# Expert-output scatter of the routed FFN: completion counting split by tile parity, with ordering between neighbouring tiles decided by expert ownership

A Trainium2 kernel in raw Bass, reviewed for correctness before it was run.

## The reference

~~~python
import numpy as np
import jax
import jax.numpy as jnp
def _softmax(x, axis=-1):
    return jax.nn.softmax(x, axis=axis)
def _gelu(x):
    return jax.nn.gelu(x, approximate=True)
def _silu(x):
    return jax.nn.silu(x)
def _sigmoid(x):
    return jax.nn.sigmoid(x)
def _layernorm(x, axis=-1, eps=1e-05):
    m = jnp.mean(x, axis=axis, keepdims=True)
    v = jnp.var(x, axis=axis, keepdims=True)
    return (x - m) / jnp.sqrt(v + eps)
def _scatter_add(tgt, idx, src, axis=0):
    return tgt.at[idx].add(src)
def _segment_sum(src, seg, n):
    return jax.ops.segment_sum(src, seg, n)
kernel_name = 'mk_gnn_ffn_d1_gnn_r32_0107b0'
def setup_inputs(seed: int=0):
    np.random.seed(seed)
    _w = jnp.asarray
    def _rec_inputs():
        import jax
        import jax.numpy as jnp
        _gk = jax.random.key(seed)
        x = -8.776e-05 + 1 * jax.random.normal(jax.random.fold_in(_gk, 1), (625, 256), jnp.float32)
        src = jax.random.randint(jax.random.fold_in(_gk, 2), (20000,), 0, 625, jnp.int32)
        dst = jnp.minimum((625 * jax.random.uniform(jax.random.fold_in(_gk, 3), (20000,)) ** 2.0).astype(jnp.int32), 19999)
        _o = jnp.argsort(dst, stable=True)
        src = src[_o]
        dst = dst[_o]
        return (x, src, dst)
    x, src, dst = _rec_inputs()
    def _L0_gnn_setup():
        import jax, jax.numpy as jnp
        import numpy as np
        N = 625
        E = 10000
        DIN = 256
        DOUT = 256
        L = 3
        def _edge_conv(x, src, dst, W, b):
            xi = x[dst]
            xj = x[src]
            m = jnp.concatenate([xi, xj - xi], axis=-1) @ W + b
            s = jax.ops.segment_sum(m, dst, num_segments=N)
            cnt = jax.ops.segment_sum(jnp.ones((dst.shape[0],), m.dtype), dst, num_segments=N)
            return s / jnp.maximum(cnt, 1.0)[:, None]
        key = jax.random.key(seed)
        ks = jax.random.split(key, 4 + 2 * L)
        x = jax.random.normal(ks[0], (N, DIN), dtype=jnp.float32)
        edge_index = jax.random.randint(ks[1], (2, E), 0, N, dtype=jnp.int64)
        scale = 0.05
        inp = {'x': x, 'edge_index': edge_index}
        din = DIN
        for l in range(L):
            inp[f'W{l}'] = jax.random.normal(ks[2 + l], (2 * din, DOUT), dtype=jnp.float32) * scale
            inp[f'b{l}'] = jnp.zeros((DOUT,), dtype=jnp.float32)
            din = DOUT
        cat_dim = DIN + L * DOUT
        inp['Wf'] = jax.random.normal(ks[2 + L], (cat_dim, DOUT), dtype=jnp.float32) * scale
        inp['bf'] = jnp.zeros((DOUT,), dtype=jnp.float32)
        return inp
    _L0_gnn_all = _L0_gnn_setup()
    _L0_gnn_in = {k: v for k, v in _L0_gnn_all.items() if k in ('W0', 'b0', 'W1', 'b1', 'W2', 'b2', 'Wf', 'bf')}
    del _L0_gnn_all
    def _L0_ffn_setup():
        import jax, jax.numpy as jnp
        import numpy as np
        B, S, D, E, H, K = (4, 128, 256, 8, 512, 2)
        key = jax.random.key(seed)
        ks = jax.random.split(key, 6)
        x = jax.random.normal(ks[0], (B, S, D), jnp.float32)
        Wg = jax.random.normal(ks[1], (D, E), jnp.float32) * 0.02
        bg = jnp.zeros((E,), jnp.float32)
        W1 = jax.random.normal(ks[2], (E, D, H), jnp.float32) * 0.02
        b1 = jnp.zeros((E, H), jnp.float32)
        W2 = jax.random.normal(ks[3], (E, H, D), jnp.float32) * 0.02
        b2 = jnp.zeros((E, D), jnp.float32)
        return {'x': x, 'Wg': Wg, 'bg': bg, 'W1': W1, 'b1': b1, 'W2': W2, 'b2': b2}
    _L0_ffn_all = _L0_ffn_setup()
    _L0_ffn_in = {k: v for k, v in _L0_ffn_all.items() if k in ('Wg', 'bg', 'W1', 'b1', 'W2', 'b2')}
    del _L0_ffn_all
    return {'x': x, 'src': src, 'dst': dst, 'L0_gnn_W0': _L0_gnn_in['W0'], 'L0_gnn_b0': _L0_gnn_in['b0'], 'L0_gnn_W1': _L0_gnn_in['W1'], 'L0_gnn_b1': _L0_gnn_in['b1'], 'L0_gnn_W2': _L0_gnn_in['W2'], 'L0_gnn_b2': _L0_gnn_in['b2'], 'L0_gnn_Wf': _L0_gnn_in['Wf'], 'L0_gnn_bf': _L0_gnn_in['bf'], 'L0_ffn_Wg': _L0_ffn_in['Wg'], 'L0_ffn_bg': _L0_ffn_in['bg'], 'L0_ffn_W1': _L0_ffn_in['W1'], 'L0_ffn_b1': _L0_ffn_in['b1'], 'L0_ffn_W2': _L0_ffn_in['W2'], 'L0_ffn_b2': _L0_ffn_in['b2']}
def reference(x, src, dst, L0_gnn_W0, L0_gnn_b0, L0_gnn_W1, L0_gnn_b1, L0_gnn_W2, L0_gnn_b2, L0_gnn_Wf, L0_gnn_bf, L0_ffn_Wg, L0_ffn_bg, L0_ffn_W1, L0_ffn_b1, L0_ffn_W2, L0_ffn_b2):
    import jax
    import jax.numpy as jnp
    def _L0_gnn_ref(x, edge_index, W0, b0, W1, b1, W2, b2, Wf, bf):
        import jax, jax.numpy as jnp
        import numpy as np
        N = 625
        E = 10000
        DIN = 256
        DOUT = 256
        L = 3
        def _edge_conv(x, src, dst, W, b):
            xi = x[dst]
            xj = x[src]
            m = jnp.concatenate([xi, xj - xi], axis=-1) @ W + b
            s = jax.ops.segment_sum(m, dst, num_segments=N)
            cnt = jax.ops.segment_sum(jnp.ones((dst.shape[0],), m.dtype), dst, num_segments=N)
            return s / jnp.maximum(cnt, 1.0)[:, None]
        src, dst = (edge_index[0], edge_index[1])
        xs = [x]
        h = x
        for W, b in ((W0, b0), (W1, b1), (W2, b2)):
            h = jax.nn.relu(_edge_conv(h, src, dst, W, b))
            xs.append(h)
        cat = jnp.concatenate(xs, axis=-1)
        return cat @ Wf + bf
    def _L0_ffn_ref(x, Wg, bg, W1, b1, W2, b2):
        import jax, jax.numpy as jnp
        import numpy as np
        B, S, D, E, H, K = (4, 128, 256, 8, 512, 2)
        Bv, Sv, Dv = x.shape
        gate_scores = x @ Wg + bg
        _, idx = jax.lax.top_k(gate_scores, K)
        mask = jax.nn.one_hot(idx, E, dtype=x.dtype).sum(axis=-2)
        xf = x.reshape(-1, Dv)
        mf = mask.reshape(-1, E)
        h = jax.nn.gelu(jnp.einsum('td,edh->teh', xf, W1) + b1[None], approximate=False)
        y = jnp.einsum('teh,ehd->ted', h, W2) + b2[None]
        out = jnp.einsum('ted,te->td', y, mf)
        return out.reshape(Bv, Sv, Dv)
    edge_index = jnp.stack([src, dst])
    x = x + _L0_gnn_ref(_layernorm(x, axis=-1), edge_index, L0_gnn_W0, L0_gnn_b0, L0_gnn_W1, L0_gnn_b1, L0_gnn_W2, L0_gnn_b2, L0_gnn_Wf, L0_gnn_bf)
    x = x + _L0_ffn_ref(_layernorm(x, axis=-1)[None], L0_ffn_Wg, L0_ffn_bg, L0_ffn_W1, L0_ffn_b1, L0_ffn_W2, L0_ffn_b2)[0]
    return x
_drawn_inputs = setup_inputs
def setup_inputs(seed=0):
    import zlib
    import numpy as np
    out = dict(_drawn_inputs(seed))
    spreads = {'L0_gnn_b0': (0.0, 0.1),
     'L0_gnn_b1': (0.0, 0.1),
     'L0_gnn_b2': (0.0, 0.1),
     'L0_gnn_bf': (0.0, 0.1),
     'L0_ffn_bg': (0.0, 0.1),
     'L0_ffn_b1': (0.0, 0.346),
     'L0_ffn_b2': (0.0, 0.1)}
    factors = {}
    for name, (base, spread) in spreads.items():
        noise = np.random.default_rng([zlib.crc32(name.encode()), seed]).standard_normal(out[name].shape)
        drawn = base * np.exp(spread * noise) if base else spread * noise
        out[name] = jnp.asarray(drawn.astype(out[name].dtype))
    for name, factor in factors.items():
        out[name] = (out[name] * factor).astype(out[name].dtype)
    return out
~~~

## The kernel before

This version passed the check below.

Parts that the change does not touch are left out, as marked.

~~~python
import concourse.bass as bass
from concourse import mybir
from contextlib import ExitStack
import numpy as np
NODES = 625
EDGES = 20000
D = 256
LEVELS = 3
EXPERTS = 8
HID = 512
EPS = 1e-5
P = 128
NT = -(-NODES // P)
NPAD = NT * P
LAST = NODES - (NT - 1) * P
KC = D // P
HC = HID // P
EP = 125
ET = EDGES // EP
EH = 2
EQ = ET // EH
assert EP * ET == EDGES and EQ * EH == ET and EQ <= P
CT = 4
UNITS = ET // CT
UNROLL = 8
RING = 4
TURNS = UNITS // UNROLL
PANES = 4
TURN_W = (9, 10, 13, 17, 19)
CHUNKS = UNROLL + 2 * (UNITS - UNROLL)
KSLOT = NT * max(TURN_W) * CT
SPLIT = 3 * P
SPLIT_CHUNK = UNROLL + 2 * (UNITS - 2 * UNROLL)
# ... lines 34 to 42 left out
WD = 36
GRING = 2
AW = NPAD + WD
MAX_PASSES = -(-NODES // WD)
LOW = 32
KEY = 1024
assert 2 * CT * EP < 4096
assert GRING * NT * WD * CT <= RING * KSLOT
WARM_GATE, WARM_ROUTE, WARM_GATHER = 6, 22, 14
ROUND = float(2 ** 30)
NOT_PICKED = 4096.0
MAX_TILES = (2 * NODES + EXPERTS * (P - 1)) // P
MAX_PAIRS = MAX_TILES // 2
SLOT_TILES = 2 * (MAX_PAIRS + 2)
SPARE = NODES
FIXED = -(-2 * NODES // P)
AHEAD = 5
assert FIXED % 4 == 2 and SPARE + P <= NPAD + P
def build(nc, x, src, dst, W, B, Wf, bf, Wg, bg, W1, b1, W2, b2, out):
    f32, f32r = mybir.dt.float32, mybir.dt.float32r
    bf16, i32, i16, u32 = mybir.dt.bfloat16, mybir.dt.int32, mybir.dt.int16, mybir.dt.uint32
    ALU = mybir.AluOpType
    ACT = mybir.ActivationFunctionType
    AX = mybir.AxisListType
    ds = bass.ds
    ctx = ExitStack()
    with ctx:
        def sb(name, shape, dt, scope=ctx):
            return scope.enter_context(nc.sbuf_tensor(name, shape, dt))
        def sem(name):
            return ctx.enter_context(nc.semaphore(name))
# ... lines 74 to 91 left out
        x2_rows = nc.dram_tensor("x2_rows", (NPAD + P, D), f32, kind="Internal").ap()
# ... lines 93 to 122 left out
        src_nat = sb("src_nat", [EQ, EH, EP], i32, gnn)
        dst_nat = sb("dst_nat", [EQ, EH, EP], i32, gnn)
        hi_nat = sb("hi_nat", [EQ, EH, EP], i32, gnn)
        lo_nat = sb("lo_nat", [EQ, EH, EP], i32, gnn)
        edge_nat = sb("edge_nat", [EQ, 2, EH, EP], f32, gnn)
        edge_key = sb("edge_key", [EP, ET], f32, gnn)
# ... lines 129 to 131 left out
        span_bc = sb("span_bc", [P, 2, CHUNKS], f32, gnn)
        base_i = sb("base_i", [1, CHUNKS], i32, gnn)
        limit = sb("limit", [1, CHUNKS], f32, gnn)
        base_floor = sb("base_floor", [1, CHUNKS], f32, gnn)
        over = sb("over", [1, CHUNKS], f32, gnn)
        flags = sb("flags", [1, 2 * CHUNKS], f32, gnn)
        meta = sb("meta", [1, 1], f32, gnn)
        meta_i = sb("meta_i", [1, 1], i32, gnn)
        edge_turn = sb("edge_turn", [EP, 2, UNROLL * CT], i16, gnn)
        steps = sb("steps", [1, MAX_PASSES], f32, gnn)
        passes_i = sb("passes_i", [1, 1], i32, gnn)
        gnn.close()
        ffn = ExitStack()
# ... lines 145 to 163 left out
        slot_1 = sb("slot_1", [P, 2, NT], f32, ffn)
        slot_i = sb("slot_i", [P, 2, NT], i32, ffn)
        tile_pos_i = sb("tile_pos_i", [P, 2, 2, NT], i32, ffn)
        tile_pos = sb("tile_pos", [P, 2, 2, NT], bf16, ffn)
        place_0 = sb("place_0", [P, NT], f32, ffn)
        place_1 = sb("place_1", [P, NT], f32, ffn)
        from_1 = sb("from_1", [P, 2, NT], f32, ffn)
        in_1 = sb("in_1", [P, 2, NT], f32, ffn)
        in_tile = sb("in_tile", [P, 2, SLOT_TILES, NT], bf16, ffn)
        tile_start = sb("tile_start", [1, SLOT_TILES], f32, ffn)
        tile_no = sb("tile_no", [P, SLOT_TILES], bf16, ffn)
        row_part = sb("row_part", [P, 2, NT], bf16, ffn)
        iota_pos = sb("iota_pos", [P, P, 2 * NT], bf16, ffn)
        hot_place = sb("hot_place", [P, P, 2 * NT], bf16, ffn)
        row_in_tile = sb("row_in_tile", [P, 2, 2, SLOT_TILES, NT], bf16, ffn)
        spare_row = sb("spare_row", [P, 1], f32, ffn)
        unused = sb("unused", [P, SLOT_TILES], f32, ffn)
        row_high = sb("row_high", [P, SLOT_TILES], f32, ffn)
        row_1 = sb("row_1", [P, SLOT_TILES], f32, ffn)
        row_of = sb("row_of", [P, SLOT_TILES], i32, ffn)
        past = sb("past", [1, SLOT_TILES, EXPERTS], f32, ffn)
        owner = sb("owner", [1, SLOT_TILES + 1], f32, ffn)
        owner_i = sb("owner_i", [1, SLOT_TILES + 1], i32, ffn)
        pairs_i = sb("pairs_i", [1, 2], i32, ffn)
        iota_p = sb("iota_p", [P, P], f32, ffn)
        hot_slot = sb("hot_slot", [P, 2, NT, P], f32, ffn)
        x2_f = sb("x2_f", [P, NT, D], f32, ffn)
        xg = sb("xg", [P, FIXED + 2, D], f32, ffn)
        row_put = sb("row_put", [P, 2], i32, ffn)
        row_get = sb("row_get", [P, 2], i32, ffn)
        xt = sb("xt", [P, KC, 2 * P], f32, ffn)
        h_pre = sb("h_pre", [P, 2, HID], f32, ffn)
        h_act = sb("h_act", [P, 2, HID], f32, ffn)
        h_t = sb("h_t", [P, HC, P], f32, ffn)
        warm = sb("warm", [P, NT], f32, ffn)
        y_sb = sb("y_sb", [P, 4, D], f32, ffn)
        ffn.close()
        bank = [ctx.enter_context(nc.psum_tensor(f"bank{i}", [P, 512], f32)) for i in range(2)]
        cnt_ps = ctx.enter_context(nc.psum_tensor("cnt_ps", [P, 1024], f32))
        bank += [cnt_ps[:, 0:512], cnt_ps[:, 512:1024]]
        bank += [ctx.enter_context(nc.psum_tensor("bank4", [P, 512], f32))]
        g_ps = [ctx.enter_context(nc.psum_tensor(f"g_ps{i}", [P, 512], f32)) for i in range(3)]
        def g_tile(t):
# ... lines 207 to 278 left out
        ys_ready = sem("ys_ready")
        z_done = sem("z_done")
        g_done = sem("g_done")
        x1_ready = sem("x1_ready")
        sum_ps = sem("sum_ps")
        xc_t_ps = sem("xc_t_ps")
        xc_t_ready = sem("xc_t_ready")
        score_ps = sem("score_ps")
        both_ready = sem("both_ready")
        prefix_ps = sem("prefix_ps")
        hot_ready = sem("hot_ready")
        gathered = sem("gathered")
        x2_f_done = sem("x2_f_done")
        x2_stored = sem("x2_stored")
        get_taken = sem("get_taken")
        put_taken = sem("put_taken")
        x_got = [sem(f"x_got{b}") for b in range(FIXED + 2)]
        x_t_done = sem("x_t_done")
        scattered = sem("scattered")
        xt_ready = sem("xt_ready")
        up_done = sem("up_done")
        pre_ready = sem("pre_ready")
        act_ready = sem("act_ready")
        t_done = sem("t_done")
        h_t_ready = sem("h_t_ready")
        down_done = sem("down_done")
        y_ready = sem("y_ready")
        experts_ready = sem("experts_ready")
        row_pairs_ready = sem("row_pairs_ready")
        row_ps = sem("row_ps")
        rows_ready = sem("rows_ready")
        pool_turn = sem("pool_turn")
        x1_stored = sem("x1_stored")
        all_scattered = sem("all_scattered")
        block = ctx.enter_context(nc.Block())
        x_rows = x[0:(NT - 1) * P, :].rearrange("(t p) d -> p t d", p=P)
        HALVES = [(0, 3 * P), (3 * P, NPAD)]
        Z_OUT = [(h, c) for h in range(2) for c in range(KC)]
# ... lines 317 to 327 left out
        def ys_bank(l, t):
            return bank[(4, 2, 3, 2, 3)[t] if l == 0 else (4, 2, 3)[t % 3]][:, 0:D]
        COLS = [slice(0, SPLIT), slice(SPLIT, NPAD)]
        def gather_ps(h):
            return (bank[0], g_ps[1])[h][:, 0:D].rearrange("p (k s) -> p k s", k=KC)
        def pairs(eng):
            return eng.value_load(pairs_i[0:1, 0:1], min_val=1, max_val=MAX_PAIRS - FIXED // 2)
        def odd_tile(eng):
            return eng.value_load(pairs_i[0:1, 1:2], min_val=0, max_val=1)
        def experts_of(kind, a, b):
            _, ids = nc.values_load_multi_w_load_instructions(
                owner_i[0:1, a:b], engines=(kind,), min_val=0, max_val=EXPERTS - 1,
                skip_runtime_bounds_check_because="a count of at most EXPERTS, cut to EXPERTS - 1 just above")
            return ids
        def xc_bank(t):
            return (bank[0], bank[1], g_ps[0], g_ps[1], bank[0])[t][:, 0:D]
        def up_bank(s):
            return (bank[1], g_ps[0])[s % 2]
        def expert_of(eng, s):
            return eng.value_load(owner_i[0:1, ds(s, 1)], min_val=0, max_val=EXPERTS - 1)
        def pane(k):
            return (bank[0], bank[1], g_ps[1], g_ps[2])[k % PANES][:, 0:NT * TURN_W[turn_of_chunk(k)]]
        def hot_keys(u, n=1):
            w, r = TURN_W[u // UNROLL], u % RING
            slots = hot_key[:].rearrange("p (r f) -> p r f", r=RING)
            return slots[:, r:r + n, 0:NT * w * CT].rearrange("p r (w i) -> p r w i", i=CT)
        def turn_keys(g):
            o = NT * sum(TURN_W[:g]) * CT
            return key_tables[:, o:o + NT * TURN_W[g] * CT].rearrange("p (n w i) -> p n w i", n=NT, i=CT)
        iota_key = key_tables[:, 0:NT * WD * CT].rearrange("p (f i) -> p f i", i=CT)
        gen_span = diag[:, 0:2, 0:UNITS]
        gen_width, gen_base_i = over[:, 0:UNITS], base_i[:, 0:UNITS]
        needed, widest, passes = flags[:, 0:MAX_PASSES], flags[:, CHUNKS:CHUNKS + 1], meta[:]
        def gen_keys():
            return hot_key[:, 0:GRING * NT * WD * CT].rearrange("p (r w i) -> p r w i", r=GRING, i=CT)
        def gen_pane(c):
            return bank[c % 2][:, 0:NT * WD].rearrange("p (n w) -> p n w", n=NT)
        def pass_count(eng):
            return eng.value_load(passes_i[0:1, 0:1], min_val=1, max_val=MAX_PASSES)
        def general(eng):
            return eng.value_load(meta_i[0:1, 0:1], min_val=0, max_val=1)
        def gen_start(eng, c):
            return eng.value_load(gen_base_i[0:1, ds(c, 1)], min_val=0, max_val=NPAD)
        def edge_cols(a):
            return bank[3 + a][0:EP, 0:ET].rearrange("p (j q) -> p q j", j=EH)
# ... lines 373 to 375 left out
        def _(sp):
# ... lines 377 to 405 left out
                    sp.wait_ge(consts, 9)
                    for e in range(EXPERTS):
                        sp.dma_start(b1_bc[:, e, :], b1[e].partition_broadcast(P)).then_inc(b1_in, 16)
                    sp.dma_start(b2_bc[:], b2.rearrange("e d -> (e d)").partition_broadcast(P)
                                 .rearrange("p (e d) -> p e d", e=EXPERTS)).then_inc(b2_in, 16)
            sp.wait_ge(x1_ready, NT)
            sp.dma_start(out[0:(NT - 1) * P, :].rearrange("(t p) d -> p t d", p=P), x1_sb[:, 0:NT - 1, :])\
                .then_inc(x1_stored, 16)
            sp.dma_start(out[(NT - 1) * P:NODES, :], x1_sb[0:LAST, NT - 1, :]).then_inc(x1_stored, 16)
            sp.dma_start(out[SPARE:, :], x1_sb[:, 0, :]).then_inc(x1_stored, 16)
            sp.wait_ge(x2_f_done, NT)
            sp.dma_start(x2_rows[0:NPAD, :].rearrange("(t p) d -> p t d", p=P), x2_f[:]).then_inc(x2_stored, 16)
            sp.dma_start(x2_rows[NPAD:, :], x2_f[:, 0, :]).then_inc(x2_stored, 16)
            sp.wait_ge(experts_ready, 2)
            more = pairs(sp)
            is_odd = odd_tile(sp)
            for h in range(2):
                sp.wait_ge(x_got[h], more * 16 + 16)
            sp.wait_ge(scattered, more * 32 + is_odd * 16 + FIXED * 16)
            sp.sem_inc(all_scattered, 1)
        @block.gpsimd
        def _(pool):
            n = [0]
            def chain(ins):
                n[0] += 1
                ins.then_inc(pool_chain, 1)
                pool.wait_ge(pool_chain, n[0])
            pool.memset(x_sb[:, NT - 1, :], 0.0).then_inc(x_zeroed, 1)
            chain(pool.memset(ident[:], 0.0))
            pool.affine_select(out=ident[:], in_=ident[:], compare_op=ALU.not_equal, fill=1.0, base=0,
                               pattern=[[-1, P]], channel_multiplier=1).then_inc(consts, 1)
            pool.iota(count_lo[:], pattern=[[1, P]], base=0, channel_multiplier=0,
                      allow_small_or_imprecise_dtypes=True).then_inc(consts, 1)
            pool.iota(count_key[:], pattern=[[KEY, NT], [1, max(TURN_W)]], base=0, channel_multiplier=0,
                      allow_small_or_imprecise_dtypes=True).then_inc(consts, 1)
            pool.memset(ones_sq[:].bitcast(f32), 1.0).then_inc(consts, 1)
            pool.memset(b_rows[:], 0.0).then_inc(b_zeroed, 1)
# ... lines 443 to 447 left out
            pool.memset(ones_bf[:], 1.0).then_inc(consts, 1)
            pool.iota(steps[:], pattern=[[WD, MAX_PASSES]], base=0, channel_multiplier=0,
                      allow_small_or_imprecise_dtypes=True).then_inc(consts, 1)
            pool.memset(a_f[:], 0.0).then_inc(a_zeroed, 1)
            chain(pool.memset(tri_bf[:], 0.0))
            pool.affine_select(out=tri_bf[:], in_=tri_bf[:], compare_op=ALU.is_ge, fill=1.0, base=0,
                               pattern=[[-1, P]], channel_multiplier=1).then_inc(consts, 1)
            pool.wait_ge(consts, 1)
            chain(pool.tensor_tensor(row_mask[:], ident[:, 0:LEVELS + 1], ident[:, LOW:LOW + LEVELS + 1], ALU.add))
            pool.tensor_copy(row_pick[:], row_mask[:, LEVELS:].broadcast_to((P, P))).then_inc(b_ready, 1)
            pool.wait_ge(var_ready, 1)
            pool.wait_ge(rstd_rough, 1)
            chain(pool.tensor_tensor(newton[:], rstd[:], rstd[:], ALU.mult))
            chain(pool.tensor_tensor(newton[:], newton[:], var_eps[:], ALU.mult))
            chain(pool.tensor_scalar(newton[:], newton[:], -0.5, 1.5, ALU.mult, ALU.add))
            chain(pool.tensor_tensor(rstd[:], rstd[:], newton[:], ALU.mult))
            chain(pool.tensor_tensor(shift[:], mv[:, :, 0], rstd[:], ALU.mult))
            pool.tensor_scalar(shift[:], shift[:], -1.0, None, ALU.mult).then_inc(rstd_ready, 1)
            pool.wait_ge(small_in, 16 * 2 * (LEVELS + 1))
            chain(pool.tensor_copy(b_split[:], b_rows[:]))
# ... lines 468 to 470 left out
            for l in range(1, LEVELS):
                pool.tensor_tensor(b_level[:, l - 1, :], b_split[:].bitcast(f32),
                                   row_mask[:, l:l + 1].broadcast_to((P, D)), ALU.mult).then_inc(b_ready, 1)
            def split_weights(l):
                r = l % 2
# ... lines 476 to 501 left out
            pool.tensor_scalar(flags[:, 2 * CHUNKS - 2:], lo[:, SPLIT_CHUNK:SPLIT_CHUNK + 2], -1.0,
                               float(SPLIT - 1), ALU.mult, ALU.add).then_inc(flagged, 1)
            pool.wait_ge(a_added, 2 * NT)
            pool.iota(iota_key.rearrange("p (n w) i -> p n w i", n=NT),
                      pattern=[[KEY, NT], [1, WD], [0, CT]], base=0, channel_multiplier=0,
                      allow_small_or_imprecise_dtypes=True).then_inc(consts, 1)
            split_weights(1)
            for l in range(2, LEVELS + 1):
                split_weights(l)
            pool.wait_ge(x1_ready, NT)
            small = dict(allow_small_or_imprecise_dtypes=True)
            pool.iota(iota_e[:], pattern=[[0, NT], [1, EXPERTS]], base=0, channel_multiplier=0, **small)\
                .then_inc(ffn_consts, 1)
            pool.memset(round_off[:], -ROUND).then_inc(ffn_consts, 1)
            pool.memset(slot_end[:], 0.0).then_inc(ffn_consts, 1)
            pool.wait_ge(ffn_consts, 3)
            pool.affine_select(out=iota_e[:], in_=iota_e[:], compare_op=ALU.is_ge, fill=-1.0, base=NODES - 1,
                               pattern=[[-P, NT], [0, EXPERTS]], channel_multiplier=-1).then_inc(ffn_consts, 1)
            pool.iota(iota_p[:], pattern=[[1, P]], base=1, channel_multiplier=0, **small).then_inc(ffn_consts, 1)
            pool.iota(tile_start[:], pattern=[[P, SLOT_TILES]], base=0, channel_multiplier=0, **small)\
                .then_inc(ffn_consts, 1)
            pool.iota(tile_no[:], pattern=[[1, SLOT_TILES]], base=1, channel_multiplier=0, **small).then_inc(ffn_consts, 1)
            pool.iota(row_part[:, 0, :], pattern=[[1, NT]], base=0, channel_multiplier=0, **small).then_inc(ffn_consts, 1)
            pool.iota(row_part[:, 1, :], pattern=[[0, NT]], base=1, channel_multiplier=1, **small).then_inc(ffn_consts, 1)
            pool.iota(spare_row[:], pattern=[[0, 1]], base=SPARE + 1, channel_multiplier=1, **small).then_inc(ffn_consts, 1)
            pool.iota(iota_pos[:], pattern=[[1, P], [0, 2 * NT]], base=0, channel_multiplier=0, **small)\
                .then_inc(ffn_consts, 1)
            pool.wait_ge(rows_ready, 1)
            pool.wait_ge(x2_stored, 32)
            def gather(b, rows):
                pool.indirect_dma_start(
                    out=xg[:, b, :], out_offset=None, in_=x2_rows,
                    in_offset=bass.IndirectOffsetOnAxis(ap=rows, axis=0)).then_inc(x_got[b], 16)
            def scatter(b, rows):
                pool.indirect_dma_start(
                    out=out, out_offset=bass.IndirectOffsetOnAxis(ap=rows, axis=0),
                    in_=y_sb[:, b, :], in_offset=None, compute_op=ALU.add).then_inc(scattered, 16)
            for s in range(2, AHEAD):
                gather(s, row_of[:, s:s + 1])
            pool.wait_ge(x1_stored, 48)
            for s in range(FIXED):
                if s:
                    pool.wait_ge(scattered, s * 16)
                pool.wait_ge(y_ready, s + 1)
                scatter(s % 4, row_of[:, s:s + 1])
                if AHEAD + s < FIXED + 4:
                    gather((AHEAD + s) % (FIXED + 2), row_of[:, AHEAD + s:AHEAD + s + 1])
            more = pairs(pool)
            is_odd = odd_tile(pool)
            def next_put(s, h):
                pool.tensor_copy(row_put[:, h:h + 1], row_of[:, ds(s, 1)]).then_inc(put_taken, 1)
            def late_scatter(s, h, n_late):
                pool.wait_ge(put_taken, n_late)
                pool.wait_ge(y_ready, s + 1)
                pool.wait_ge(scattered, s * 16)
                pool.sem_inc(pool_turn, 1)
                scatter(2 + h, row_put[:, h:h + 1])
            pool.tensor_copy(row_put[:, 0:1], row_of[:, FIXED:FIXED + 1]).then_inc(put_taken, 1)
            with pool.Fori(0, more) as p:
                for h in range(2):
                    s = p * 2 + (FIXED + h)
                    late_scatter(s, h, p * 2 + (h + 1))
                    next_put(s + 1, 1 - h)
                    pool.wait_ge(x_t_done, s + 1)
                    pool.tensor_copy(row_get[:, h:h + 1], row_of[:, ds(s + 4, 1)]).then_inc(get_taken, 1)
                    pool.wait_ge(get_taken, p * 2 + (h + 1))
                    pool.sem_inc(pool_turn, 1)
                    gather(h, row_get[:, h:h + 1])
            with pool.If(is_odd > 0):
                late_scatter(more * 2 + FIXED, 0, more * 2 + 1)
        @block.scalar
        def _(act):
            act.wait_ge(consts, 1)
            act.activation(std[:], ident[:, 0:NT], ACT.Sqrt)
            act.activation(a_hi[:, 2:, :], ident[:, 0:1].unsqueeze(2).broadcast_to((P, NT - 2, AW)), ACT.Copy,
                           scale=0.0).then_inc(a_zeroed, 1)
            def key_table(g):
                w = TURN_W[g]
                act.copy(turn_keys(g), count_key[:, :, 0:w].unsqueeze(3).broadcast_to((P, NT, w, CT)))\
                    .then_inc(tables, 1)
            act.wait_ge(consts, 2)
            act.copy(iota_lo[:], count_lo[:].unsqueeze(2).broadcast_to((P, P, CT))).then_inc(tables, 1)
            act.wait_ge(edge_lo_done, 1)
            act.copy(edge_nat[:, 0, :, :], lo_nat[:]).then_inc(edge_nat_done, 1)
            act.wait_ge(consts, 3)
            key_table(0)
            act.wait_ge(edge_t_done, 1)
            act.copy(edge_rel[:, 0, :].rearrange("p (q j) -> p q j", j=EH), edge_cols(0)).then_inc(edge_col_done, 1)
# ... lines 590 to 592 left out
            def chunk_starts(a):
                _, starts = nc.values_load_multi_w_load_instructions(
                    base_i[0:1, a:a + 8], engines=(mybir.EngineType.Activation,), min_val=0, max_val=NODES - 1,
                    skip_runtime_bounds_check_because="the least of a chunk's node numbers, which are below NODES")
                return starts
            def write_pair(g, a, starts):
                for k in (a, a + 1):
                    act.wait_ge(pane_done, k + 1)
                    if k >= 2:
                        act.wait_ge(a_written, k - 1)
                    act.copy((a_hi, a_f)[k % 2][:, :, ds(starts[k - a], TURN_W[g])],
                             pane(k).rearrange("p (n w) -> p n w", n=NT)).then_inc(a_written, 1)
            def write_chunks(g, a, b):
# ... lines 606 to 681 left out
            own0_out(3)
            def gen_write_turn(turn, g):
                for c in range(UNROLL):
                    start = gen_start(act, g * UNROLL + c)
                    act.wait_ge(gen_written, turn * UNROLL + (c + 2))
                    act.wait_ge(gen_done, turn * UNROLL + (c + 1))
                    act.copy(a_f[:, :, ds(start, WD)], gen_pane(c)).then_inc(gen_written, 1)
            act.wait_ge(meta_ready, 1)
            with act.If(general(act) > 0):
# ... lines 691 to 759 left out
        def _(dve):
# ... lines 761 to 828 left out
            chain(last)
            dve.tensor_scalar(var_eps[:], mv[:, :, 1], EPS, None, ALU.add).then_inc(var_ready, 1)
            dve.wait_ge(tables, 3)
            dve.wait_ge(edge_col_done, 3)
# ... lines 833 to 861 left out
            chain(dve.tensor_reduce(meta[:], flags[:], AX.X, ALU.max))
            dve.tensor_scalar(meta_i[:], meta[:], 0.0, None, ALU.is_ge).then_inc(meta_ready, 1)
            def ys_lower(l, t):
                dve.wait_ge(ys_hi_done, l * NT + t + 1)
# ... lines 866 to 892 left out
            def gen_windows():
# ... lines 894 to 896 left out
                dve.tensor_copy(gen_base_i, gen_span[0:1, 0, :]).then_inc(gen_base, 1)
            def gen_hot_turn(turn, g):
                dve.tensor_copy(edge_turn[:], edge_rel[:, :, ds(g * (UNROLL * CT), UNROLL * CT)])\
                    .then_inc(gen_turn, 1)
                dve.wait_ge(gen_turn, turn + 1)
                for c in range(0, UNROLL, GRING):
                    dve.wait_ge(gen_free, turn * UNROLL + (c + GRING))
                    pair = edge_turn[:, :, c * CT:(c + GRING) * CT].rearrange("p a (c i) -> p a c i", i=CT)
                    dve.tensor_tensor(hot_lo[:, 0:GRING, :, :],
                                      iota_lo[0:EP].unsqueeze(1).broadcast_to((EP, GRING, P, CT)),
                                      pair[:, 0].unsqueeze(2).broadcast_to((EP, GRING, P, CT)), ALU.is_equal)
                    dve.tensor_tensor(gen_keys(),
                                      iota_key[0:EP].unsqueeze(1).broadcast_to((EP, GRING, NT * WD, CT)),
                                      pair[:, 1].unsqueeze(2).broadcast_to((EP, GRING, NT * WD, CT)), ALU.is_equal)\
                        .then_inc(gen_hot, GRING)
                dve.wait_ge(gen_hot, turn * UNROLL + UNROLL)
            with dve.If(general(dve) > 0):
                for a, op in ((0, ALU.min), (1, ALU.max)):
# ... lines 915 to 922 left out
                dve.wait_ge(gen_step, 6)
                dve.tensor_scalar(needed, steps[:], widest, None, ALU.is_le).then_inc(gen_step, 1)
                dve.wait_ge(gen_step, 7)
                dve.tensor_reduce(passes, needed, AX.X, ALU.add).then_inc(gen_step, 1)
# ... lines 927 to 946 left out
            def scale_own0(i):
                cols, c = part(i)
                dve.wait_ge(own0_ready, i + 1)
                dve.tensor_tensor(z0[:, c, cols], z0[:, c, cols], cnt_f[:, cols], ALU.mult).then_inc(own0_scaled, 1)
            def add_gathered(i):
                cols, c = part(i)
# ... lines 953 to 987 left out
            for t in range(NT):
                same_bank = [u for u in range(NT) if u // 2 == t // 2]
                dve.wait_ge(g_done, same_bank[-1] + 1)
                dve.scalar_tensor_tensor(x1_sb[:, t, :], g_tile(t), rdeg_col[:, t:t + 1], x1_sb[:, t, :],
                                         ALU.mult, ALU.add).then_inc(x1_ready, 1)
                if t == same_bank[-1]:
                    dve.wait_ge(x1_ready, t + 1)
# ... lines 995 to 999 left out
            chain(last)
            dve.tensor_scalar(var_eps[:], mv[:, :, 1], EPS, None, ALU.add).then_inc(var_ready, 1)
            tokens = (P, NT, EXPERTS)
            dve.wait_ge(sum_ps, 1)
# ... lines 1004 to 1014 left out
            mark(dve.tensor_tensor(score[:], bank[4][:, 0:NT * EXPERTS].rearrange("p (t e) -> p t e", t=NT), mean_sum[:],
                                   ALU.subtract))
            dve.tensor_scalar(rstd[:], rstd_half[:], 2.0, None, ALU.mult).then_inc(shift_ready, 1)
            dve.scalar_tensor_tensor(shift[:], mv[:, :, 0], -2.0, rstd_half[:], ALU.mult, ALU.mult).then_inc(shift_ready, 1)
            wait_marked()
            chain(dve.tensor_tensor(score[:], score[:], bias_std[:], ALU.add))
# ... lines 1021 to 1049 left out
            one_hot(0, place_0, 3, NT)
            spread_e = (1, SLOT_TILES, EXPERTS)
            spread = (P, 2, SLOT_TILES, NT)
            mark(dve.tensor_tensor(past[:], tile_start[:].unsqueeze(2).broadcast_to(spread_e),
                                   slot_end[0:1, 1:].unsqueeze(1).broadcast_to(spread_e), ALU.is_ge))
            mark(dve.tensor_tensor(slot_pick[:], pick[:], slot[:].unsqueeze(1).broadcast_to(two), ALU.mult))
            wait_marked()
            mark(dve.tensor_reduce(owner[:, 0:SLOT_TILES], past[:], AX.X, ALU.add))
            mark(dve.tensor_scalar(owner[:, SLOT_TILES:], slot_end[0:1, EXPERTS:], 1.0 / P, -float(FIXED), ALU.mult, ALU.add))
            mark(dve.tensor_reduce(slot_1[:], slot_pick[:], AX.X, ALU.add))
            wait_marked()
            mark(dve.tensor_scalar(owner[:, 0:SLOT_TILES], owner[:, 0:SLOT_TILES], float(EXPERTS - 1), None, ALU.min))
            mark(dve.tensor_scalar(owner[:, SLOT_TILES:], owner[:, SLOT_TILES:], 2.0, None, ALU.max))
            mark(dve.tensor_scalar(from_1[:], slot_1[:], float(P), None, ALU.subtract))
            wait_marked()
            mark(dve.tensor_copy(owner_i[:], owner[:]))
            mark(dve.scalar_tensor_tensor(in_1[:], from_1[:], float(P), from_1[:], ALU.is_le, ALU.mult))
            wait_marked()
            dve.tensor_single_scalar(pairs_i[:, 0:1], owner_i[:, SLOT_TILES:], 1, ALU.arith_shift_right)\
                .then_inc(experts_ready, 1)
            dve.tensor_single_scalar(pairs_i[:, 1:2], owner_i[:, SLOT_TILES:], 1, ALU.bitwise_and)\
                .then_inc(experts_ready, 1)
            chain(dve.tensor_tensor(place_1[:], in_1[:, 0, :], in_1[:, 1, :], ALU.max))
            mark(dve.tensor_scalar(slot_i[:], slot_1[:], float(P - 1), None, ALU.add))
            one_hot(1, place_1, 0, NT)
            def add_b1(s, h, e):
                dve.wait_ge(up_done, s + 1)
                dve.tensor_tensor(h_pre[:, h, :], up_bank(h)[:, :], b1_bc[:, ds(e, 1), :], ALU.add).then_inc(pre_ready, 1)
            def add_b2(s, b, e):
                dve.wait_ge(down_done, s + 1)
                dve.tensor_tensor(y_sb[:, b, :], bank[3][:, 0:D], b2_bc[:, ds(e, 1), :], ALU.add).then_inc(y_ready, 1)
            dve.wait_ge(experts_ready, 2)
            e_of = experts_of(mybir.EngineType.DVE, 0, 2)
            wait_marked()
            mark(dve.tensor_single_scalar(tile_pos_i[:, 0], slot_i[:], 7, ALU.arith_shift_right))
# ... lines 1085 to 1090 left out
            mark(dve.tensor_tensor(in_tile[:], tile_pos[:, 0].unsqueeze(2).broadcast_to(spread),
                                   tile_no[:].unsqueeze(1).unsqueeze(3).broadcast_to(spread), ALU.is_equal))
            dve.tensor_tensor(hot_place[:], iota_pos[:],
                              tile_pos[:, 1].rearrange("p k t -> p (k t)").unsqueeze(1).broadcast_to((P, P, 2 * NT)),
                              ALU.is_equal).then_inc(row_pairs_ready, 1)
            wait_marked()
            parts_of = (P, 2, 2 * SLOT_TILES, NT)
            dve.tensor_tensor(row_in_tile[:].rearrange("p c k s t -> p c (k s) t"),
                              in_tile[:].rearrange("p k s t -> p (k s) t").unsqueeze(1).broadcast_to(parts_of),
                              row_part[:].unsqueeze(2).broadcast_to(parts_of), ALU.mult).then_inc(row_pairs_ready, 1)
            e_of = e_of + experts_of(mybir.EngineType.DVE, 2, FIXED + 1)
            dve.wait_ge(row_ps, 1)
            high, low = bank[4][:, 0:SLOT_TILES], bank[4][:, SLOT_TILES:2 * SLOT_TILES]
            mark(dve.tensor_scalar(row_high[:], high, float(P), -1.0, ALU.mult, ALU.add))
            mark(dve.tensor_scalar(unused[:], low, 0.0, spare_row[:], ALU.is_equal, ALU.mult))
            wait_marked()
            mark(dve.tensor_tensor(row_1[:], row_high[:], low, ALU.add))
            wait_marked()
            dve.tensor_tensor(row_of[:], row_1[:], unused[:], ALU.add).then_inc(rows_ready, 1)
            add_b1(1, 1, e_of[1])
            dve.wait_ge(b2_in, 16)
            for s in range(FIXED):
                if s:
                    dve.wait_ge(act_ready, s)
                    add_b1(s + 1, (s + 1) % 2, e_of[s + 1])
                if s >= 4:
                    dve.wait_ge(scattered, 16 * (s - 3))
                add_b2(s, s % 4, e_of[s])
            more = pairs(dve)
            with dve.Fori(0, more) as p:
                for h in range(2):
                    s = p * 2 + (FIXED + h)
                    e_up = expert_of(dve, s + 1)
                    e_down = expert_of(dve, s)
                    dve.wait_ge(act_ready, s)
                    add_b1(s + 1, 1 - h, e_up)
                    dve.wait_ge(scattered, s * 16 - 16)
                    add_b2(s, 2 + h, e_down)
            with dve.If(odd_tile(dve) > 0):
                s = more * 2 + FIXED
                dve.wait_ge(scattered, s * 16 - 16)
                add_b2(s, 2, expert_of(dve, s))
        @block.tensor
        def _(pe):
            def exact3(out_, lhs, rhs, first, last):
                (lh, ll), (rh, rl) = lhs, rhs
                pe.matmul(out_, lh, rh, start=first, stop=False, skip_group_check=True)
                pe.matmul(out_, lh, rl, start=False, stop=False, skip_group_check=True)
                return pe.matmul(out_, ll, rh, start=False, stop=last, skip_group_check=True)
            def keep_clock(n):
                for _ in range(n):
                    pe.matmul(bank[3][:, 0:P], ones_bf[:], ones_bf[:], start=True, stop=True)
            pe.wait_ge(consts, 4)
            pe.wait_ge(span_ready, 1)
            pe.matmul(span_cols(0), ones_sq[0:EQ, :].bitcast(f32), span_diag[:, 0, :], start=True, stop=True)\
                .then_inc(span_ps, 1)
            pe.wait_ge(edge_nat_done, 2)
            for a in (1, 0):
                for j in range(EH):
# ... lines 1150 to 1231 left out
            own0_product(3)
            def gen_sum_turn(turn, g):
                for c in range(UNROLL):
                    start = gen_start(pe, g * UNROLL + c)
                    pe.wait_ge(gen_written, turn * UNROLL + (c + 1))
                    if c % GRING == 0:
                        pe.wait_ge(gen_hot, turn * UNROLL + (c + GRING))
                    for i in range(CT):
                        last = pe.matmul(bank[c % 2][:, 0:NT * WD], hot_lo[:, c % GRING, :, i],
                                         gen_keys()[:, c % GRING, :, i], start=i == 0, stop=False, skip_group_check=True)
                    last.then_inc(gen_free, 1)
                    pe.wait_ge(gen_written, turn * UNROLL + (c + 2))
                    pe.matmul(gen_pane(c), ident[:], a_f[:, :, ds(start, WD)], start=False, stop=True,
                              skip_group_check=True).then_inc(gen_done, 1)
# ... lines 1246 to 1448 left out
_INS = ["x", "src", "dst"] + [f"L0_gnn_{n}" for n in ("W0", "b0", "W1", "b1", "W2", "b2", "Wf", "bf")] \
    + [f"L0_ffn_{n}" for n in ("Wg", "bg", "W1", "b1", "W2", "b2")]
def kernel(**inputs):
# ... lines 1452 to 1455 left out
    for name in _INS:
        a = np.ascontiguousarray(inputs[name])
        arrays[f"in_{name}"] = a
        ap[name] = nc.dram_tensor(f"in_{name}", a.shape, mybir.dt.from_np(a.dtype), kind="ExternalInput").ap()
    out = nc.dram_tensor("out_rows", (SPARE + P, D), mybir.dt.float32, kind="ExternalOutput").ap()
# ... lines 1461 to 1467 left out
~~~

## The change

The scatter-adds of expert output tiles into `out` used to run strictly one after another. Tiles of one expert hold different tokens, so two neighbouring tiles of the same expert never add to the same row and may be in flight together. The change counts completions in two semaphores, one per tile parity. It computes on VectorE a table `turn_i` that says how many tiles of the other parity each scatter must wait for, leaving out the immediate predecessor when `owner` is equal.

~~~diff
--- before.py
+++ after.py
@@ -184,8 +184,11 @@
         past = sb("past", [1, SLOT_TILES, EXPERTS], f32, ffn)
         owner = sb("owner", [1, SLOT_TILES + 1], f32, ffn)
         owner_i = sb("owner_i", [1, SLOT_TILES + 1], i32, ffn)
         pairs_i = sb("pairs_i", [1, 2], i32, ffn)
+        turn_base = sb("turn_base", [1, SLOT_TILES], f32, ffn)
+        same_expert = sb("same_expert", [1, SLOT_TILES], f32, ffn)
+        turn_i = sb("turn_i", [1, SLOT_TILES], i32, ffn)
         iota_p = sb("iota_p", [P, P], f32, ffn)
         hot_slot = sb("hot_slot", [P, 2, NT, P], f32, ffn)
         x2_f = sb("x2_f", [P, NT, D], f32, ffn)
         xg = sb("xg", [P, FIXED + 2, D], f32, ffn)
@@ -293,9 +296,12 @@
         get_taken = sem("get_taken")
         put_taken = sem("put_taken")
         x_got = [sem(f"x_got{b}") for b in range(FIXED + 2)]
         x_t_done = sem("x_t_done")
-        scattered = sem("scattered")
+        scattered = [sem(f"scattered{h}") for h in range(2)]
+        turn_base_ready = sem("turn_base_ready")
+        same_ready = sem("same_ready")
+        turn_ready = sem("turn_ready")
         xt_ready = sem("xt_ready")
         up_done = sem("up_done")
         pre_ready = sem("pre_ready")
         act_ready = sem("act_ready")
@@ -342,8 +348,10 @@
         def xc_bank(t):
             return (bank[0], bank[1], g_ps[0], g_ps[1], bank[0])[t][:, 0:D]
         def up_bank(s):
             return (bank[1], g_ps[0])[s % 2]
+        def other_turn(eng, s):
+            return eng.value_load(turn_i[0:1, ds(s, 1)], min_val=16, max_val=16 * SLOT_TILES)
         def expert_of(eng, s):
             return eng.value_load(owner_i[0:1, ds(s, 1)], min_val=0, max_val=EXPERTS - 1)
         def pane(k):
             return (bank[0], bank[1], g_ps[1], g_ps[2])[k % PANES][:, 0:NT * TURN_W[turn_of_chunk(k)]]
@@ -420,9 +428,10 @@
             more = pairs(sp)
             is_odd = odd_tile(sp)
             for h in range(2):
                 sp.wait_ge(x_got[h], more * 16 + 16)
-            sp.wait_ge(scattered, more * 32 + is_odd * 16 + FIXED * 16)
+            sp.wait_ge(scattered[0], more * 16 + is_odd * 16 + FIXED // 2 * 16)
+            sp.wait_ge(scattered[1], more * 16 + FIXED // 2 * 16)
             sp.sem_inc(all_scattered, 1)
         @block.gpsimd
         def _(pool):
             n = [0]
@@ -525,51 +534,64 @@
             pool.iota(row_part[:, 1, :], pattern=[[0, NT]], base=1, channel_multiplier=1, **small).then_inc(ffn_consts, 1)
             pool.iota(spare_row[:], pattern=[[0, 1]], base=SPARE + 1, channel_multiplier=1, **small).then_inc(ffn_consts, 1)
             pool.iota(iota_pos[:], pattern=[[1, P], [0, 2 * NT]], base=0, channel_multiplier=0, **small)\
                 .then_inc(ffn_consts, 1)
+            pool.iota(turn_base[:].rearrange("p (k h) -> p k h", h=2), pattern=[[16, SLOT_TILES // 2], [16, 2]], base=0,
+                      channel_multiplier=0, **small).then_inc(turn_base_ready, 1)
             pool.wait_ge(rows_ready, 1)
             pool.wait_ge(x2_stored, 32)
             def gather(b, rows):
                 pool.indirect_dma_start(
                     out=xg[:, b, :], out_offset=None, in_=x2_rows,
                     in_offset=bass.IndirectOffsetOnAxis(ap=rows, axis=0)).then_inc(x_got[b], 16)
-            def scatter(b, rows):
+            def scatter(h, b, rows):
                 pool.indirect_dma_start(
                     out=out, out_offset=bass.IndirectOffsetOnAxis(ap=rows, axis=0),
-                    in_=y_sb[:, b, :], in_offset=None, compute_op=ALU.add).then_inc(scattered, 16)
+                    in_=y_sb[:, b, :], in_offset=None, compute_op=ALU.add).then_inc(scattered[h], 16)
             for s in range(2, AHEAD):
                 gather(s, row_of[:, s:s + 1])
             pool.wait_ge(x1_stored, 48)
             for s in range(FIXED):
-                if s:
-                    pool.wait_ge(scattered, s * 16)
+                if s == 3:
+                    pool.wait_ge(turn_ready, 1)
+                    _, turns = nc.values_load_multi_w_load_instructions(
+                        turn_i[0:1, 3:FIXED], engines=(mybir.EngineType.Pool,), min_val=16, max_val=16 * SLOT_TILES,
+                        skip_runtime_bounds_check_because="16 for each earlier tile of the other half, the last left out or not")
+                if s >= 2:
+                    pool.wait_ge(scattered[s % 2], s // 2 * 16)
+                if s in (1, 2):
+                    pool.wait_ge(scattered[1 - s % 2], 16)
+                elif s:
+                    pool.wait_ge(scattered[1 - s % 2], turns[s - 3])
                 pool.wait_ge(y_ready, s + 1)
-                scatter(s % 4, row_of[:, s:s + 1])
+                scatter(s % 2, s % 4, row_of[:, s:s + 1])
                 if AHEAD + s < FIXED + 4:
                     gather((AHEAD + s) % (FIXED + 2), row_of[:, AHEAD + s:AHEAD + s + 1])
             more = pairs(pool)
             is_odd = odd_tile(pool)
             def next_put(s, h):
                 pool.tensor_copy(row_put[:, h:h + 1], row_of[:, ds(s, 1)]).then_inc(put_taken, 1)
-            def late_scatter(s, h, n_late):
+            def late_scatter(s, h, n_late, n_pairs):
+                turn = other_turn(pool, s)
                 pool.wait_ge(put_taken, n_late)
                 pool.wait_ge(y_ready, s + 1)
-                pool.wait_ge(scattered, s * 16)
+                pool.wait_ge(scattered[h], n_pairs * 16 + FIXED // 2 * 16)
+                pool.wait_ge(scattered[1 - h], turn)
                 pool.sem_inc(pool_turn, 1)
-                scatter(2 + h, row_put[:, h:h + 1])
+                scatter(h, 2 + h, row_put[:, h:h + 1])
             pool.tensor_copy(row_put[:, 0:1], row_of[:, FIXED:FIXED + 1]).then_inc(put_taken, 1)
             with pool.Fori(0, more) as p:
                 for h in range(2):
                     s = p * 2 + (FIXED + h)
-                    late_scatter(s, h, p * 2 + (h + 1))
+                    late_scatter(s, h, p * 2 + (h + 1), p)
                     next_put(s + 1, 1 - h)
                     pool.wait_ge(x_t_done, s + 1)
                     pool.tensor_copy(row_get[:, h:h + 1], row_of[:, ds(s + 4, 1)]).then_inc(get_taken, 1)
                     pool.wait_ge(get_taken, p * 2 + (h + 1))
                     pool.sem_inc(pool_turn, 1)
                     gather(h, row_get[:, h:h + 1])
             with pool.If(is_odd > 0):
-                late_scatter(more * 2 + FIXED, 0, more * 2 + 1)
+                late_scatter(more * 2 + FIXED, 0, more * 2 + 1, more)
         @block.scalar
         def _(act):
             act.wait_ge(consts, 1)
             act.activation(std[:], ident[:, 0:NT], ACT.Sqrt)
@@ -1107,15 +1129,21 @@
             mark(dve.tensor_tensor(row_1[:], row_high[:], low, ALU.add))
             wait_marked()
             dve.tensor_tensor(row_of[:], row_1[:], unused[:], ALU.add).then_inc(rows_ready, 1)
             add_b1(1, 1, e_of[1])
+            dve.tensor_tensor(same_expert[:, 1:], owner[:, 1:SLOT_TILES], owner[:, 0:SLOT_TILES - 1], ALU.is_equal)\
+                .then_inc(same_ready, 1)
+            dve.wait_ge(turn_base_ready, 1)
+            dve.wait_ge(same_ready, 1)
+            dve.scalar_tensor_tensor(turn_i[:, 1:], same_expert[:, 1:], -16.0, turn_base[:, 1:], ALU.mult, ALU.add)\
+                .then_inc(turn_ready, 1)
             dve.wait_ge(b2_in, 16)
             for s in range(FIXED):
                 if s:
                     dve.wait_ge(act_ready, s)
                     add_b1(s + 1, (s + 1) % 2, e_of[s + 1])
                 if s >= 4:
-                    dve.wait_ge(scattered, 16 * (s - 3))
+                    dve.wait_ge(scattered[s % 2], 16 * (s // 2 - 1))
                 add_b2(s, s % 4, e_of[s])
             more = pairs(dve)
             with dve.Fori(0, more) as p:
                 for h in range(2):
@@ -1123,13 +1151,13 @@
                     e_up = expert_of(dve, s + 1)
                     e_down = expert_of(dve, s)
                     dve.wait_ge(act_ready, s)
                     add_b1(s + 1, 1 - h, e_up)
-                    dve.wait_ge(scattered, s * 16 - 16)
+                    dve.wait_ge(scattered[h], p * 16 + FIXED // 2 * 16)
                     add_b2(s, 2 + h, e_down)
             with dve.If(odd_tile(dve) > 0):
                 s = more * 2 + FIXED
-                dve.wait_ge(scattered, s * 16 - 16)
+                dve.wait_ge(scattered[0], more * 16 + FIXED // 2 * 16)
                 add_b2(s, 2, expert_of(dve, s))
         @block.tensor
         def _(pe):
             def exact3(out_, lhs, rhs, first, last):
~~~

## The check

The check is the build for the chip, then a run in the instruction-level simulator with its race detector on. The run must end, and the outputs must be finite and agree with the reference within bounds. The ways it can end:

A. it passes
B. a data race: two accesses to the same memory (SBUF, PSUM or DRAM) that nothing orders, a PSUM bank conflict among them
C. a semaphore race: a wait that different increments can meet, or an increment or clear that is not ordered with a wait and can change what the wait sees
D. deadlock or hang: instructions wait on each other for ever, whether the build finds the cycle, the simulator stops, or the run times out
E. NaN or inf turns up in an output or on the way
F. wrong values: finite, but they differ from the reference by more than the check allows
G. a read of memory that was never written or still holds another tile's data, or an access out of bounds
H. the build refuses the kernel: no space, an operand or instruction that the hardware rules do not allow, or a check of the builder such as low-precision accumulation
I. the chip stops the program with an error

## The review, before the run

**Counts.** `turn_base` is 16(k+h) for tile s = 2k+h. Tile 10 gets 80 (odd tiles 1 to 9) and tile 11 gets 96 (even tiles 0 to 10), both right. An equal owner subtracts 16, which drops exactly tile s-1. The own-half wait, `s // 2 * 16` or `n_pairs * 16 + FIXED // 2 * 16`, covers s-2. Each semaphore therefore has at most one DMA in flight, so partial increments of two DMAs cannot mix. SP's final waits total 5 + more + is_odd even tiles and 5 + more odd tiles, which matches the issues. Every wait names a scatter issued earlier on Pool, so no cycle appears.

**y_sb.** In the fixed loop, slot s%4 was last read by tile s-4. `16 * (s // 2 - 1)` is 16 at s = 4, which is tile 0. In the late loop, slot 2+h waits for s-2 through `p * 16 + FIXED // 2 * 16`. Both are safe.

**Table.** `owner` is final after `wait_marked()`. `same_ready` and `turn_base_ready` precede the fused op, and Pool waits on `turn_ready` before its first load. Element 0 of `same_expert` and `turn_i` is neither written nor read. Loaded values lie between 16 and 160, inside the declared bounds. All operands start at partition 0, and the integers are small and exact. The extra SBUF is 240 bytes, and four more semaphores are needed. `turn_base` is written after `x1_ready`, when the aliased GNN buffers are dead.

**Rows of `out`.** Two tiles of one expert carry distinct tokens. The earlier one is full, so only the later one can use spare rows. This fails only when fewer than 12 tiles are real: the loop still runs 12, the empty tail tile is clamped to expert 7, and both tiles add to `SPARE + p`. With 1250 assignments over eight experts, 13 to 15 tiles are likely, so this probably does not arise. A detector that charges an indirect scatter with the whole of `out` would object regardless.

**row_put.** This place deserves the least trust. It has two columns, and scatter s takes its row indices from `row_put[:, h:h + 1]`. Right after issuing scatter s, Pool runs `next_put(s + 1, 1 - h)`, which overwrites the column used by scatter s-1.

In the old version this was safe because `late_scatter` waited `scattered >= s * 16`, which included completion of s-1. The new wait can leave s-1 out, and that is its purpose.

Take tiles 10 and 11 of one expert:
- Scatter 10 is issued with `row_put[:, 0:1]`.
- `turn_i[11]` is 96 - 16 = 80, which covers only even tiles 0 to 8, so scatter 11 is issued while 10 is in flight.
- `next_put(12, 0)` then writes `row_put[:, 0:1]`.

Other paths do not order this pair. `y_ready >= 12` comes from an `add_b2(11)` that waited on `scattered[1]`, not `scattered[0]`. `put_taken` counts only copies. The `x_t_done` wait comes after the copy. Pool's program order covers issue, not completion of the DMA that names this operand. The alternating columns suggest that the original design relied on completion.

The hazard needs an equal-owner pair at s >= 11 inside the loop. With 14 tiles there are six equal boundaries out of 13, and s = 11, 12 and 13 are all exposed, so at least one is very likely. With 13 tiles only s = 11 is exposed, at about 5 in 12. It would be harmless only if the simulator treats the index read as finished when Pool issues the DMA.

`row_get` stays safe: its wait on `x_t_done` implies that the earlier gather into that slot has landed.

Chances: A 0.33, B 0.55, C 0.02, D 0.02, E 0.01, F 0.03, G 0.01, H 0.02, I 0.01.

Forecast: B

## The result

The version failed with a data race.

~~~text
RaceCondition: Single-core race (core 0)
WRITE(row_put) without proper synchronization with prior op READ(row_put) that updates scattered0 to 96, but this WRITE only waited on scattered0 >= 80.
Prior Instruction I-431 :  PL DMACopy out=[dt.float32@out_rows_set:[[256, 753], [1, 256]]] in=[dt.float32@y_sb_set+512:[[1024, 128], [1, 256]], dt.int32@row_put_set:[[2, 128], [1, 1]], R[Pool_last_index_429]] queue=qPoolDynamic mode=Copy oob_is_err=True cce_op=AluOpType.add single_packet=False ant_dge_precooked=False  update:S[scattered0]+=16
Current Instruction I-473 :  PL TensorCopy out=[dt.int32@row_put_set:[[2, 128], [1, 1]]] in=[dt.int32@row_of_set:R[Pool_tmp_476][[20, 128], [1, 1]]]  update:S[put_taken]++1
~~~

## The repair

A later version passed the same check. Against the failing version:

~~~diff
--- before.py
+++ after.py
@@ -424,18 +424,19 @@
             sp.wait_ge(x2_f_done, NT)
             sp.dma_start(x2_rows[0:NPAD, :].rearrange("(t p) d -> p t d", p=P), x2_f[:]).then_inc(x2_stored, 16)
             sp.dma_start(x2_rows[NPAD:, :], x2_f[:, 0, :]).then_inc(x2_stored, 16)
             sp.wait_ge(experts_ready, 2)
             more = pairs(sp)
             is_odd = odd_tile(sp)
             for h in range(2):
                 sp.wait_ge(x_got[h], more * 16 + 16)
             sp.wait_ge(scattered[0], more * 16 + is_odd * 16 + FIXED // 2 * 16)
+            sp.sem_inc(all_scattered, 1)
             sp.wait_ge(scattered[1], more * 16 + FIXED // 2 * 16)
             sp.sem_inc(all_scattered, 1)
         @block.gpsimd
         def _(pool):
             n = [0]
             def chain(ins):
                 n[0] += 1
                 ins.then_inc(pool_chain, 1)
                 pool.wait_ge(pool_chain, n[0])
@@ -547,21 +548,19 @@
                 pool.indirect_dma_start(
                     out=out, out_offset=bass.IndirectOffsetOnAxis(ap=rows, axis=0),
                     in_=y_sb[:, b, :], in_offset=None, compute_op=ALU.add).then_inc(scattered[h], 16)
             for s in range(2, AHEAD):
                 gather(s, row_of[:, s:s + 1])
             pool.wait_ge(x1_stored, 48)
             for s in range(FIXED):
                 if s == 3:
                     pool.wait_ge(turn_ready, 1)
-                    _, turns = nc.values_load_multi_w_load_instructions(
-                        turn_i[0:1, 3:FIXED], engines=(mybir.EngineType.Pool,), min_val=16, max_val=16 * SLOT_TILES,
-                        skip_runtime_bounds_check_because="16 for each earlier tile of the other half, the last left out or not")
+                    turns = [other_turn(pool, v) for v in range(3, FIXED)]
                 if s >= 2:
                     pool.wait_ge(scattered[s % 2], s // 2 * 16)
                 if s in (1, 2):
                     pool.wait_ge(scattered[1 - s % 2], 16)
                 elif s:
                     pool.wait_ge(scattered[1 - s % 2], turns[s - 3])
                 pool.wait_ge(y_ready, s + 1)
                 scatter(s % 2, s % 4, row_of[:, s:s + 1])
                 if AHEAD + s < FIXED + 4:
@@ -577,24 +576,25 @@
                 pool.wait_ge(scattered[h], n_pairs * 16 + FIXED // 2 * 16)
                 pool.wait_ge(scattered[1 - h], turn)
                 pool.sem_inc(pool_turn, 1)
                 scatter(h, 2 + h, row_put[:, h:h + 1])
             pool.tensor_copy(row_put[:, 0:1], row_of[:, FIXED:FIXED + 1]).then_inc(put_taken, 1)
             with pool.Fori(0, more) as p:
                 for h in range(2):
                     s = p * 2 + (FIXED + h)
                     late_scatter(s, h, p * 2 + (h + 1), p)
-                    next_put(s + 1, 1 - h)
                     pool.wait_ge(x_t_done, s + 1)
                     pool.tensor_copy(row_get[:, h:h + 1], row_of[:, ds(s + 4, 1)]).then_inc(get_taken, 1)
                     pool.wait_ge(get_taken, p * 2 + (h + 1))
                     pool.sem_inc(pool_turn, 1)
                     gather(h, row_get[:, h:h + 1])
+                    pool.wait_ge(scattered[1 - h], p * 16 + (FIXED // 2 + h) * 16)
+                    next_put(s + 1, 1 - h)
             with pool.If(is_odd > 0):
                 late_scatter(more * 2 + FIXED, 0, more * 2 + 1, more)
         @block.scalar
         def _(act):
             act.wait_ge(consts, 1)
             act.activation(std[:], ident[:, 0:NT], ACT.Sqrt)
             act.activation(a_hi[:, 2:, :], ident[:, 0:1].unsqueeze(2).broadcast_to((P, NT - 2, AW)), ACT.Copy,
                            scale=0.0).then_inc(a_zeroed, 1)
             def key_table(g):
~~~

## Which parts matter

Each of these was run through the same check:

- the repair without its part at lines 433 to 433 (from `sp.wait_ge(scattered[1], more * 16 + FIXED // 2 * 16)`) of the failing version: passed the check
- only the part of the repair at lines 586 to 586 (from `next_put(s + 1, 1 - h)`) of the failing version: deadlocked ("DeadlockException: Deadlock detected! / simulate(): machine quiescent with 5 timeline(s) still parked — deadlock: /   core 0 I-462: parked on SemWait { wait: SyncWait { sync_type: semaphore, id: 189, ant_name: Some("put_taken"), wait_mode: sem_ge_reg, wait_value: None, wait_reg: Some("Pool_tmp_458") }, receive_overhead_ns: 8 }")
- only the part of the repair at lines 592 to 592 (from `with pool.If(is_odd > 0):`) of the failing version: failed with a data race ("RaceCondition: Single-core race (core 0) / READ(row_put) without proper synchronization with prior op WRITE(row_put) which is Pool instruction #97, but this READ is only synchronized with Pool instructions through #95. / Prior Instruction I-451 :  PL TensorCopy wait:S[scattered1]>=R[Pool_tmp_424] out=[dt.int32@row_put_set+1:[[2, 128], [1, 1]]] in=[dt.int32@row_of_set:R[Pool_tmp_435][[20, 128], [1, 1]]]  update:S[put_taken]++1")
- the repair without its part at lines 586 to 586 (from `next_put(s + 1, 1 - h)`) of the failing version: failed with a data race ("RaceCondition: Single-core race (core 0) / READ(row_put) without proper synchronization with prior op WRITE(row_put) which is Pool instruction #97, but this READ is only synchronized with Pool instructions through #95. / Prior Instruction I-500 :  PL TensorCopy wait:S[scattered1]>=R[Pool_tmp_473] out=[dt.int32@row_put_set+1:[[2, 128], [1, 1]]] in=[dt.int32@row_of_set:R[Pool_tmp_484][[20, 128], [1, 1]]]  update:S[put_taken]++1")
- the repair without its part at lines 592 to 592 (from `with pool.If(is_odd > 0):`) of the failing version: deadlocked ("DeadlockException: Deadlock detected! / simulate(): machine quiescent with 5 timeline(s) still parked — deadlock: /   core 0 I-4780: parked on SemWait { wait: SyncWait { sync_type: semaphore, id: 97, ant_name: Some("barrier_Pool_Activation_PE_DVE_SP_release"), wait_mode: sem_ge_imm, wait_value: Some(1), wait_reg: None }, receive_overhead_ns: 4 }")
- only the part of the repair at lines 433 to 433 (from `sp.wait_ge(scattered[1], more * 16 + FIXED // 2 * 16)`) of the failing version: failed with a data race, as before

## Why

**The fault.** `row_put` has two columns. A late scatter takes its row indices from one of them: `scatter(h, 2 + h, row_put[:, h:h + 1])`. Straight after it, in the same half-pass, `next_put(s + 1, 1 - h)` overwrites the other column, whose last reader, from s = 11 on, is scatter s-1.

Before the change, `pool.wait_ge(scattered, s * 16)` in `late_scatter` covered every earlier scatter, s-1 included. The change replaced it with an own-half wait, which reaches s-2, and `pool.wait_ge(scattered[1 - h], turn)`. When neighbouring tiles have equal owners, `turn` omits s-1. The order on `out` was redesigned, but the reuse of `row_put` had leaned on the same wait.

**The arithmetic.** The fixed loop scatters tiles 0, 2, 4, 6 and 8 on `scattered[0]`, which makes 80. The scatter that raises it to 96 is therefore tile 10, at p = 0, h = 0. The message agrees: `y_sb_set+512` is slot 2 and the `row_put_set` index operand has no offset, so it is column 0.

The offending write also goes to column 0, so it is a `next_put` of an h = 1 half-pass. At p = 0 that is `next_put(12, 0)`, after scatter 11. By then Pool has waited for 80 in tile 10's own-half wait and for `turn_i[11]`. With different owners the latter would be 96 and would order the write. The reported 80 means it was 96 - 16, so `owner` is equal for tiles 10 and 11 in this run.

The fixed loop is not exposed, because its scatters index `row_of`, which is not rewritten there.

**The repair.** Two parts remove the fault together. One deletes `next_put(s + 1, 1 - h)` from its old place. The other puts it at the end of the half-pass, behind `pool.wait_ge(scattered[1 - h], p * 16 + (FIXED // 2 + h) * 16)`. For h = 1, p = 0 that wait is 96, exactly scatter 10. For h = 0 it is 80 + 16p, which covers the last odd scatter.

This is a cure: the column is rewritten only after its reader has completed. It equals the own-half wait that scatter s+1 makes anyway (80 + 16p for h = 0, 96 + 16p for h = 1). Scatters s and s+1 may therefore still overlap.

**The runs of parts.**
- The deletion alone leaves one `put_taken` increment, the copy before the loop. The first wait that cannot be met is tile 11's, for 2. It stands later on Pool than that copy, and no later instruction holds the missing increment. The tool reports a park on `put_taken`.
- The new put alone leaves two puts per half-pass. In the first, `put_taken` goes from 1 to 2 by the old put and to 3 by the new one. Tile 11 waits for 2, so the second write of column 1 is not ordered before its read. The reported write waits on `scattered1` and targets `row_put_set+1`, which fits the new put of an h = 0 half-pass.
- Leaving out either part of the full repair fails in the same two ways: the race on the double put, or a deadlock. That deadlock's printed line shows one parked timeline at a barrier, not the Pool wait.
- The extra `sp.sem_inc(all_scattered, 1)` is irrelevant to the fault: the repair passes without it, and alone it leaves the race as before.

**Not settled.** No run isolates the rewrite of `turns` with `other_turn`. By reading, it loads the same elements and does not touch `row_put`. The two `next_put` parts without it were not run. Neither was the new wait placed in front of the put in its old position, which by reading would order the same pair.

## On a chip

If the chip still reads the index column after the overwrite, part of tile 10's output would be added at tile 12's rows, giving wrong values without an error. The Trainium skill's "GPSIMD Engine Reference" says that Pool program order is no barrier between the Q7 cores, but nothing shown says when an indirect DMA has finished reading its indices, so real harm is possible and not established.

## The review in hindsight

The review was right in letter, buffer and tile pair. The deciding step was to ask what else the old wait had protected: "In the old version this was safe because `late_scatter` waited `scattered >= s * 16`, which included completion of s-1."

It then worked the reuse out with numbers: tiles 10 and 11, a `turn_i[11]` of 80, and `next_put(12, 0)` writing column 0. The message gives the same column, the same 80 and a completion at 96. It also closed three other paths that might have ordered the pair: `y_ready`, `put_taken`, and that half-pass's `x_t_done` wait, which stands after the copy.

The doubt it left open was whether the simulator ends the index read when Pool issues the DMA. The message answers that: the tool ties the READ of `row_put` to the scatter's update of `scattered0` to 96. The 0.33 on passing reflects that doubt and the unknown tile count. No real flaw shows in the steps that bear on the fault.

## What to carry to other kernels

When a completion wait is weakened so that two transfers may overlap, list every buffer the old wait protected, including small index operands, and not only the destination that motivated the change. For each ping-pong column, compare the semaphore value its last reader raises with the largest value the writing engine has waited for before the next write, and check whether two DMAs on that semaphore can be in flight at once, since their partial increments can then meet the wait early. When a buffer fill is moved, move its semaphore increment with it and leave no second copy behind: here a missing fill deadlocked and a doubled one raced.
